# A change to a kernel

A Trainium2 kernel in raw Bass. Each change is traced through the code before it is run; then its result is given, and at the end why.

## The inputs

The reference program's inputs, by name, type and shape:

~~~text
x: float32 [12500, 64]
src: int32 [400000]
dst: int32 [400000]
edge_attr_64: float32 [400000, 64]
L0_gnn_W_lin: float32 [64, 64]
L0_gnn_b_lin: float32 [64]
L0_gnn_W1_agg: float32 [64, 16]
L0_gnn_W1_root: float32 [64, 16]
L0_gnn_b1: float32 [16]
L0_gnn_W2_agg: float32 [16, 64]
L0_gnn_W2_root: float32 [16, 64]
L0_gnn_b2: float32 [64]
L1_gnn_Wn: float32 [64, 64]
L1_gnn_bn: float32 [64]
L1_gnn_We1: float32 [64, 64]
L1_gnn_be1: float32 [64]
L1_gnn_We2: float32 [64, 64]
L1_gnn_be2: float32 [64]
L1_gnn_Wc: float32 [64, 64]
L1_gnn_bc: float32 [64]
L1_gnn_Wp: float32 [64, 64]
L1_gnn_bp: float32 [64]
~~~

## The kernel

This version passes the check below. Parts that the changes do not touch are left out, as marked.

~~~python
import concourse.bass as bass
import concourse.mybir as mybir
from contextlib import ExitStack
F32 = mybir.dt.float32
I32 = mybir.dt.int32
ALU = mybir.AluOpType
ACT = mybir.ActivationFunctionType
AX = mybir.AxisListType
P = 128
V = 12500
E = 400000
F = 64
H = 16
LOG2 = 0.6931471805599453
EPS = 1e-5
SLOTS = 25
EB = P * SLOTS
NB = E // EB
PAIRS = (SLOTS + 1) // 2
HALVES = ((0, 13), (13, SLOTS))
GROUPS = ((0, 4), (4, 7), (7, 10), (10, 13))
NG = len(GROUPS)
WIN = 128
NW = -(-V // WIN)
VP = NW * WIN
SUB = 125
NSUB = 4
CH = SUB * NSUB
NC = V // CH
assert NB * EB == E and NC * CH == V
MSG0 = 48
ONES_AT = 32
def gnn_kernel(nc, x, src, dst, edge, W_lin, b_lin, W1_agg, W1_root, b1, W2_agg, W2_root, b2,
               WnT, bn, We1T, be1, We2T, be2, WcT, bc, WpT, bp, out):
    ctx = ExitStack()
    with ctx:
        def sb(name, shape, dt=F32):
            return ctx.enter_context(nc.sbuf_tensor(name, shape, dt))
        def pb(name, shape):
            return ctx.enter_context(nc.psum_tensor(name, shape, F32))
        def sem(name):
            return ctx.enter_context(nc.semaphore(name))
        p1_table = nc.dram_tensor("p1_table", (V, H), F32).ap()
        h1_table = nc.dram_tensor("h1_table", (V, H), F32).ap()
        hn_table = nc.dram_tensor("hn_table", (V, F), F32).ap()
        src_v = src.rearrange("(n p j) -> n p j", p=P, j=SLOTS)
        dst_v = dst.rearrange("(n p j) -> p n j", p=P, j=SLOTS)
        edge_v = edge.rearrange("(n p j) f -> n p (j f)", p=P, j=SLOTS)
        def chunks(t):
            return t.rearrange("(c s q) f -> c q s f", s=NSUB, q=SUB)
        x_v, out_v = chunks(x), chunks(out)
        p1_v, h1_v, hn_v = chunks(p1_table), chunks(h1_table), chunks(hn_table)
        ident = sb("ident", [P, P])
        iota_i = sb("iota_i", [P, P], I32)
        iota_row = sb("iota_row", [P, WIN])
        win_base_i = sb("win_base_i", [P, NW], I32)
        win_base = sb("win_base", [P, NW])
        upto = sb("upto", [P, P])
        zeros = sb("zeros", [F, CH])
        ones_row = sb("ones_row", [1, P])
        ones_blk = sb("ones_blk", [F, P])
        w_lin = sb("w_lin", [F, F])
        w1a = sb("w1a", [F, H])
# ... lines 64 to 85 left out
        be2_wide = sb("be2_wide", [P, 8 * F])
        dst_f = sb("dst_f", [P, NB, SLOTS])
        dst_ext = sb("dst_ext", [P, 2, NB])
        ext_t = sb("ext_t", [NB, 2])
        ext_i = sb("ext_i", [NB, 2], I32)
        win_lo = sb("win_lo", [NB, 1])
        win_hi = sb("win_hi", [NB, 1])
        win_n = sb("win_n", [NB, 1])
        win_row = sb("win_row", [1, NB])
        visits = sb("visits", [1, 3 * NB], I32)
        src_i = [sb(f"src_i{u}", [P, SLOTS], I32) for u in range(2)]
        hot = [sb(f"hot{h}", [P, b - a, WIN]) for h, (a, b) in enumerate(HALVES)]
        big = sb("big", [P, 2, SLOTS * F])
        rows = [big[:, u, :].rearrange("p (j f) -> p j f", f=F) for u in range(2)]
        msgs = [big[:, u, 0:SLOTS * MSG0].rearrange("p (j f) -> p j f", f=MSG0) for u in range(2)]
        acc = sb("acc", [F, VP])
        shared = sb("shared", [P, V])
        hT = shared[0:H, :]
        XE = (SLOTS + 1) * F
        x_e = [shared[:, u * XE:(u + 1) * XE] for u in range(2)]
        xT_e, lg1, s1, gate_e, lg2 = (shared[:, k * XE:(k + 1) * XE] for k in range(2, 7))
        x1 = sb("x1", [SUB, NC * NSUB, F])
        x_n = [sb(f"x_n{b}", [SUB, NSUB, F]) for b in range(2)]
        nT = [sb(f"nT{b}", [F, CH]) for b in range(2)]
        nT2 = [sb(f"nT2_{b}", [F, CH]) for b in range(2)]
        h_chunk = [sb(f"h_chunk{b}", [H, CH]) for b in range(2)]
        inv_deg = sb("inv_deg", [H, CH])
        o_small = [sb(f"o_small{b}", [SUB, NSUB, H]) for b in range(2)]
        o_wide = [sb(f"o_wide{b}", [SUB, NSUB, F]) for b in range(2)]
        yv = [sb(f"yv{b}", [SUB, NSUB, F]) for b in range(2)]
        sq = sb("sq", [SUB, NSUB, F])
        st_sum = sb("st_sum", [SUB, NSUB])
        st_mean = sb("st_mean", [SUB, NSUB])
        st_var = [sb(f"st_var{b}", [SUB, NSUB]) for b in range(2)]
        st_rstd = [sb(f"st_rstd{b}", [SUB, NSUB]) for b in range(2)]
        x1_var = sb("x1_var", [SUB, NC * NSUB])
        x1_rstd = sb("x1_rstd", [SUB, NC * NSUB])
        bank = [pb(f"bank{i}", [P, 512]) for i in range(8)]
        waited = sem("waited")
        weights_in = sem("weights_in")
        dst_in = sem("dst_in")
        iotas = sem("iotas")
        consts = sem("consts")
        small = sem("small")
        ext_psum = sem("ext_psum")
        ext_sb = sem("ext_sb")
        visit_psum = sem("visit_psum")
        be2_psum = sem("be2_psum")
        setup_done = sem("setup_done")
        a_x_in = [sem(f"a_x_in{b}") for b in range(2)]
        a_xT_psum = sem("a_xT_psum")
        a_xT = sem("a_xT")
        a_h_psum = sem("a_h_psum")
        a_h = sem("a_h")
        a_p_psum = sem("a_p_psum")
        a_out = sem("a_out")
        a_root = sem("a_root")
        a_store = [sem(f"a_store{b}") for b in range(2)]
        loads = [(w_lin[:, :], W_lin), (w1a[:, :], W1_agg), (w1r[:, :], W1_root), (w2a[:, :], W2_agg),
                 (w2r[:, :], W2_root), (wn[:, :], WnT), (wc[:, 0:F], WcT), (wc[:, F:2 * F], WcT), (wp[:, :], WpT), (we2[:, :], We2T),
                 (c_lin[:, :], b_lin), (c_b1[:, :], b1), (c_bc[:, :], bc),
                 (c_be1[0:F, :], be1), (c_be1[F:P, :], be1),
# ... lines 148 to 150 left out
        ALL_IN = 16 * (len(loads) + len(corners))
        def chunks_of(eng, *stages):
            lags = [lag for _, lag in stages]
            since = 2 * -(-(max(lags) + 2) // 2)
            to = NC - NC % 2
            def step(t, g=None):
                for stage, lag in stages:
                    if g is None and not 0 <= t - lag < NC:
                        continue
                    if g is None:
                        stage(t - lag, (t - lag) // 2, (t - lag) % 2)
                    else:
                        stage(2 * g + (t - lag), g + (t - lag) // 2, (t - lag) % 2)
            for t in range(since):
                step(t)
            with eng.Fori(since // 2, to // 2) as g:
                for b in range(2):
                    step(b, g)
            for t in range(to, NC + max(lags)):
                step(t)
        def later(c):
            return not isinstance(c, int) or c >= 2
        def wait_chunk(eng, signal, c):
            eng.wait_ge(signal, c + 1)
        def wait_freed(eng, signal, c):
            if later(c):
                eng.wait_ge(signal, c - 1)
        def wait_stored(eng, stores, c, g, b):
            if later(c):
                eng.wait_ge(stores[b], 16 * g)
        def all_stored(eng, stores):
            eng.wait_ge(stores[0], 16 * (NC - NC // 2))
            eng.wait_ge(stores[1], 16 * (NC // 2))
        def features(ps):
            return ps[0:SUB, 0:NSUB * F].rearrange("q (s f) -> q s f", f=F)
        with nc.Block() as block:
            @block.sync
            def _(sp):
                def load_x(c, g, b):
                    wait_freed(sp, a_xT_psum, c)
                    sp.dma_start(x_n[b][:, :, :], x_v[c]).then_inc(a_x_in[b], 16)
                    if isinstance(c, int) and c == 1:
                        sp.dma_start(dst_f[:, :, :].bitcast(I32), dst_v).then_inc(dst_in, 16)
                def store_p1(c, g, b):
                    wait_chunk(sp, a_out, c)
                    sp.dma_start(p1_v[c], o_small[b][:, :, :]).then_inc(a_store[b], 16)
                chunks_of(sp, (load_x, 0), (store_p1, 2))
                all_stored(sp, a_store)
            @block.gpsimd
            def _(pool):
                pool.memset(ident[:, :], 0.0)
                pool.memset(upto[:, :], 1.0)
                pool.memset(zeros[:, :], 0.0)
                pool.memset(ones_row[:, :], 1.0)
                pool.memset(ones_blk[:, :], 1.0)
                pool.memset(we1_2[:, :], 0.0)
                pool.memset(we2_2[:, :], 0.0)
                pool.iota(iota_i[:, :], pattern=[[1, WIN]], base=0, channel_multiplier=0)
                pool.iota(win_base_i[:, :], pattern=[[WIN, NW]], base=0, channel_multiplier=0).then_inc(iotas, 1)
                pool.wait_ge(iotas, 1)
                pool.affine_select(out=ident[:, :], in_=ident[:, :], compare_op=ALU.not_equal, fill=1.0,
                                   base=0, pattern=[[-1, P]], channel_multiplier=1)
                pool.affine_select(out=upto[:, :], in_=upto[:, :], compare_op=ALU.is_ge, fill=0.0,
                                   base=0, pattern=[[1, P]], channel_multiplier=-1)
                pool.memset(acc[:, :], 0.0)
                pool.memset(big[:, :, :], 1.0).then_inc(consts, 1)
            @block.scalar
            def _(act):
                for tile, dram in loads:
                    act.dma_start(tile, dram).then_inc(weights_in, 16)
                act.wait_ge(iotas, 1)
                for tile, dram in corners:
                    act.dma_start(tile, dram).then_inc(weights_in, 16)
                act.wait_ge(weights_in, ALL_IN)
                def x_turned(c, g, b):
                    wait_chunk(act, a_xT_psum, c)
                    act.copy(nT[b][:, :], bank[b][0:F, 0:CH]).then_inc(a_xT, 1)
                def h0(c, g, b):
                    wait_chunk(act, a_h_psum, c)
                    wait_freed(act, a_p_psum, c)
                    act.activation(nT2[b][:, :], bank[2 + b][0:F, 0:CH], ACT.Identity,
                                   bias=c_lin[:, :]).then_inc(a_h, 1)
                chunks_of(act, (x_turned, 0), (h0, 1))
            @block.tensor
            def _(pe):
                pe.wait_ge(consts, 1)
                pe.wait_ge(weights_in, ALL_IN)
                def turn_x(c, g, b):
                    pe.wait_ge(a_x_in[b], 16 * (g + 1))
                    pe.sem_inc(waited, 1)
                    for s in range(NSUB):
                        last = pe.transpose(bank[b][0:F, s * SUB:(s + 1) * SUB], x_n[b][:, s, :],
                                            ident[0:SUB, 0:SUB])
                    last.then_inc(a_xT_psum, 1)
                def h0(c, g, b):
                    wait_chunk(pe, a_xT, c)
                    pe.sem_inc(waited, 1)
                    pe.matmul(bank[2 + b][0:F, 0:CH], w_lin[:, :], nT[b][:, :], start=True,
                              stop=True).then_inc(a_h_psum, 1)
                def products(c, g, b):
                    wait_chunk(pe, a_h, c)
                    wait_freed(pe, a_out, c)
                    pe.sem_inc(waited, 1)
                    for s in range(NSUB):
                        pe.matmul(bank[4 + b][0:SUB, s * H:(s + 1) * H], nT2[b][:, s * SUB:(s + 1) * SUB],
                                  w1a[:, :], start=True, stop=True)
                    pe.matmul(bank[6 + b][0:H, 0:CH], w1r[:, :], nT2[b][:, :], start=True,
                              stop=True).then_inc(a_p_psum, 1)
                chunks_of(pe, (turn_x, 0), (h0, 1), (products, 2))
                pe.wait_ge(small, 1)
                for k in range(2):
                    last = pe.transpose(bank[4][0:NB, k * P:(k + 1) * P], dst_ext[:, k, :], ident[:, :])
                last.then_inc(ext_psum, 1)
                pe.wait_ge(a_out, NC)
                pe.wait_ge(ext_sb, 1)
                pe.matmul(bank[5][0:1, 0:NB], win_n[:, :], upto[0:NB, 0:NB], start=True, stop=True)
                pe.matmul(bank[5][0:1, NB:2 * NB], win_n[:, :], ident[0:NB, 0:NB], start=True, stop=True)
                pe.matmul(bank[5][0:1, 2 * NB:3 * NB], win_lo[:, :], ident[0:NB, 0:NB], start=True,
                          stop=True).then_inc(visit_psum, 1)
                pe.matmul(bank[6][:, 0:F], be1_wide[:, :], we2[:, :], start=True, stop=False)
                pe.matmul(bank[6][:, 0:F], ones_row[:, :], r_be2[:, :], start=False,
                          stop=True).then_inc(be2_psum, 1)
            @block.vector
            def _(dve):
                dve.wait_ge(iotas, 1)
                dve.tensor_copy(iota_row[:, :], iota_i[:, :])
                dve.tensor_copy(win_base[:, :], win_base_i[:, :])
                dve.wait_ge(weights_in, ALL_IN)
                dve.wait_ge(consts, 1)
                dve.tensor_scalar(n_be1[:, :], c_be1[:, :], -1.0, None, ALU.mult)
                dve.tensor_scalar(n_bc[:, :], c_bc[:, :], -1.0, None, ALU.mult)
                dve.tensor_scalar(bc_off[:, :], c_bc[:, :], -LOG2, None, ALU.add)
                dve.tensor_scalar(be1_off[:, :], c_be1[0:F, :], -LOG2, None, ALU.add)
                dve.drain()
                dve.tensor_scalar(be1_wide[:, :], ones_blk[:, :], be1_off[:, :], None, ALU.mult)
                def out_p1(c, g, b):
                    wait_chunk(dve, a_p_psum, c)
                    wait_stored(dve, a_store, c, g, b)
                    dve.tensor_scalar(hT[:, bass.ds(c * CH, CH)], bank[6 + b][0:H, 0:CH], c_b1[:, :], None, ALU.add)
                    dve.tensor_copy(o_small[b][:, :, :],
                                    bank[4 + b][0:SUB, 0:NSUB * H].rearrange("q (s f) -> q s f", f=H)).then_inc(a_out, 1)
                chunks_of(dve, (out_p1, 0))
                dve.wait_ge(dst_in, 16)
                dve.tensor_copy(dst_f[:, :, :], dst_f[:, :, :].bitcast(I32))
                dve.drain()
                dve.tensor_reduce(dst_ext[:, 0, :], dst_f[:, :, :], AX.X, ALU.min)
                dve.tensor_reduce(dst_ext[:, 1, :], dst_f[:, :, :], AX.X, ALU.max).then_inc(small, 1)
                dve.wait_ge(ext_psum, 1)
                dve.tensor_reduce(ext_t[:, 0:1], bank[4][0:NB, 0:P], AX.X, ALU.min)
                dve.tensor_reduce(ext_t[:, 1:2], bank[4][0:NB, P:2 * P], AX.X, ALU.max)
                dve.drain()
                dve.tensor_copy(ext_i[:, :], ext_t[:, :])
                dve.drain()
                dve.tensor_single_scalar(ext_i[:, :], ext_i[:, :], WIN.bit_length() - 1, ALU.arith_shift_right)
                dve.drain()
                dve.tensor_copy(win_lo[:, :], ext_i[:, 0:1])
                dve.tensor_copy(win_hi[:, :], ext_i[:, 1:2])
                dve.drain()
                dve.scalar_tensor_tensor(win_n[:, :], win_hi[:, :], 1.0, win_lo[:, :], ALU.add,
                                         ALU.subtract).then_inc(ext_sb, 1)
                dve.wait_ge(visit_psum, 1)
                dve.tensor_copy(win_row[:, :], bank[5][0:1, NB:2 * NB])
                dve.tensor_copy(visits[:, NB:2 * NB], bank[5][0:1, 0:NB])
                dve.tensor_copy(visits[:, 2 * NB:3 * NB], bank[5][0:1, 2 * NB:3 * NB])
                dve.drain()
                dve.tensor_tensor(visits[:, 0:NB], bank[5][0:1, 0:NB], win_row[:, :], ALU.subtract)
                dve.wait_ge(be2_psum, 1)
                for k in range(8):
                    dve.tensor_copy(be2_wide[:, k * F:(k + 1) * F], bank[6][:, 0:F])
        def windows(eng, n, with_first):
            since = eng.value_load(visits[0:1, bass.ds(n, 1)], min_val=0, max_val=NB * NW - 1)
            to = eng.value_load(visits[0:1, bass.ds(n + NB, 1)], min_val=1, max_val=NB * NW)
            if not with_first:
                return since, to, None
            first = eng.value_load(visits[0:1, bass.ds(n + 2 * NB, 1)], min_val=0, max_val=NW - 1)
            return since, to, first
        def edge_phase(tag, table, buf, width, cols, with_edges):
# ... lines 328 to 347 left out
            def cols_of(q):
                a, b = GROUPS[q]
                return slice(a * P, b * P), (b - a) * P
            def blocks(eng, body):
                with eng.Fori(0, NB // 2) as g:
                    for u in range(2):
                        body(2 * g + u, g, u)
                body(NB - 1, NB // 2, 0)
            with nc.Block() as block:
                @block.sync
                def _(sp):
                    def body(n, g, u):
                        if with_edges:
                            sp.wait_ge(e_used, n + 1)
                            sp.dma_start(x_e[u][:, 0:SLOTS * F], edge_v[n]).then_inc(e_in[u], 16)
                        sp.wait_ge(block_used, n + 1)
                        sp.dma_start(src_i[u][:, :], src_v[n]).then_inc(idx_in[u], 16)
                    blocks(sp, body)
                @block.gpsimd
                def _(pool):
                    def body(n, g, u):
                        pool.wait_ge(block_used, n + 1)
                        pool.wait_ge(idx_in[u], 16 * (g + 1))
                        pool.sem_inc(waited, 1)
                        for j in range(SLOTS):
                            pool.indirect_dma_start(
                                buf[u][:, j, 0:width], None, table,
                                bass.IndirectOffsetOnAxis(ap=src_i[u][:, j:j + 1], axis=0),
                            ).then_inc(gathered[u], 16)
                    blocks(pool, body)
                @block.tensor
                def _(pe):
                    pe.sem_inc(block_used, 2)
                    if with_edges:
                        pe.sem_inc(e_used, 2)
                    pe.sem_inc(hot_used[0], 1)
                    pe.sem_inc(hot_used[1], 1)
                    def transposes(n, g, u, q):
                        if q == 0:
                            pe.wait_ge(e_in[u], 16 * (g + 1))
                        a, b = GROUPS[q]
                        for k in range(a, b):
                            last = pe.transpose(pX[q % 2][:, (k - a) * P:(k - a + 1) * P],
                                                x_e[u][:, k * P:(k + 1) * P], ident[:, :])
                        last.then_inc(xT_psum, 1)
                        if q == NG - 1:
                            pe.wait_ge(xT_psum, NG * n + NG)
                            pe.sem_inc(e_used, 1)
                    def first_layer(n, g, u):
                        transposes(n, g, u, 0)
                        for q in range(NG):
                            if q + 1 < NG:
                                transposes(n, g, u, q + 1)
                            cs, w = cols_of(q)
                            pe.wait_ge(xT_made, NG * n + q + 1)
                            pe.wait_ge(u_made, NG * n + q + 1)
                            pe.matmul(pZ[q][:, 0:w], we1_2[:, :], xT_e[:, cs], start=True,
                                      stop=True).then_inc(z1_psum, 1)
                    def second_layer(n):
                        for q, (a, b) in enumerate(GROUPS):
                            pe.wait_ge(s1_made, NG * n + q + 1)
                            for k in range(a, b):
                                last = pe.matmul(pZ[q][:, (k - a) * P:(k - a + 1) * P], s1[:, k * P:(k + 1) * P],
                                                 we2_2[:, :], start=True, stop=True)
                            last.then_inc(z2_psum, 1)
                    def add_up(n, g, u):
# ... lines 414 to 418 left out
                        with pe.Fori(since, to) as visit:
                            pe.wait_ge(acc_added, visit + 1)
                            for h, (a, b) in enumerate(HALVES):
# ... lines 422 to 425 left out
                                last.then_inc(hot_used[h], 1)
                        pe.drain().then_inc(block_used, 1)
                    def body(n, g, u):
                        if with_edges:
                            ahead = (n + 1, g + u, 1 - u)
                            first_layer(*ahead)
                            add_up(n, g, u)
                            second_layer(ahead[0])
                        else:
                            add_up(n, g, u)
# ... lines 436 to 442 left out
                if with_edges:
                    @block.scalar
                    def _(act):
                        act.preload_act_table_set("natural_log_exp_and_others")
                        def log_of(o, in_, bias, made):
                            if bias is None:
                                act.activation(o, in_, ACT.Abs)
                            else:
                                act.activation(o, in_, ACT.Abs, bias=bias)
                            act.drain()
                            act.activation(o, o, ACT.Exp, scale=-1.0)
                            act.drain()
                            act.activation(o, o, ACT.Ln, bias=1.0).then_inc(made, 1)
                        with act.Fori(0, NB) as n:
                            for q in range(NG):
                                cs, w = cols_of(q)
                                act.wait_ge(xT_psum, NG * n + q + 1)
                                act.copy(xT_e[:, cs], pX[q % 2][:, 0:w]).then_inc(xT_made, 1)
                            for q in range(NG):
                                cs, w = cols_of(q)
                                act.wait_ge(z1_psum, NG * n + q + 1)
                                log_of(lg1[:, cs], pZ[q][:, 0:w], c_be1[:, :], log1_made)
                            for q in range(NG):
                                cs, w = cols_of(q)
                                act.wait_ge(u_made, NG * n + q + NG + 1)
                                log_of(lg2[:, cs], gate_e[:, cs], None, log2_made)
                @block.vector
                def _(dve):
                    dve.sem_inc(acc_added, 1)
                    if with_edges:
                        dve.sem_inc(u_made, NG)
                    def edge_network(n):
                        for q in range(NG):
                            cs, w = cols_of(q)
                            dve.wait_ge(log1_made, NG * n + q + 1)
                            dve.scalar_tensor_tensor(s1[:, cs], pZ[q][:, 0:w], n_be1[:, :], lg1[:, cs],
                                                     ALU.max, ALU.add).then_inc(s1_made, 1)
                        for q in range(NG):
                            cs, w = cols_of(q)
                            dve.wait_ge(z2_psum, NG * n + q + 1)
                            dve.tensor_tensor(gate_e[:, cs], pZ[q][:, 0:w], be2_wide[:, 0:w],
                                              ALU.add).then_inc(u_made, 1)
                        for q in range(NG):
                            cs, w = cols_of(q)
                            dve.wait_ge(log2_made, NG * n + q + 1)
                            dve.scalar_tensor_tensor(gate_e[:, cs], gate_e[:, cs], 0.0, lg2[:, cs],
                                                     ALU.max, ALU.add)
                    def add_up(n, g, u):
                        if with_edges:
                            dve.wait_ge(gathered[u], 16 * SLOTS * (g + 1))
                            dve.sem_inc(waited, 1)
                            dve.drain()
                            h = big[:, u, :]
                            dve.scalar_tensor_tensor(h, gate_e[:, 0:SLOTS * F], -LOG2, h, ALU.add,
                                                     ALU.mult).then_inc(gated, 1)
                        since, to, first = windows(dve, n, True)
                        with dve.Fori(since, to) as visit:
                            window = nc.s_assert_within(
                                visit - since + first, 0, NW - 1,
                                skip_runtime_bounds_check_because="a visit's window is that of a dst")
                            for h, (a, b) in enumerate(HALVES):
                                dve.wait_ge(hot_used[h], visit + 1)
                                d = dst_f[:, bass.ds(n, 1), a:b].rearrange("p o j -> p (o j)")
                                dve.scalar_tensor_tensor(
                                    hot[h][:, :, :], d.unsqueeze(2).to_broadcast([P, b - a, WIN]),
                                    win_base[:, bass.ds(window, 1)],
                                    iota_row[:, :].unsqueeze(1).to_broadcast([P, b - a, WIN]),
                                    ALU.subtract, ALU.is_equal).then_inc(hot_made[h], 1)
                            dve.wait_ge(hot_used[1], visit + 2)
                            dve.wait_ge(acc_added, visit + 1)
                            a_w = acc[0:cols, bass.ds(window * WIN, WIN)]
                            dve.tensor_tensor(a_w, a_w, sums[0:cols, 0:WIN], ALU.add).then_inc(acc_added, 1)
                    def body(n, g, u):
                        add_up(n, g, u)
                        if with_edges:
                            edge_network(n + 1)
                    if with_edges:
                        edge_network(0)
                    with dve.Fori(0, NB // 2) as g:
                        for u in range(2):
                            body(2 * g + u, g, u)
                    add_up(NB - 1, NB // 2, 0)
        def wide(per_row):
            return per_row.unsqueeze(2).to_broadcast([SUB, NSUB, F])
        def norm_center(dve, y, var, var_made):
            dve.drain()
            dve.tensor_reduce(st_sum[:, :], y, AX.X, ALU.add)
            dve.drain()
            dve.tensor_scalar(st_mean[:, :], st_sum[:, :], 1.0 / F, None, ALU.mult)
            dve.drain()
            dve.tensor_tensor(y, y, wide(st_mean[:, :]), ALU.subtract)
            dve.drain()
            dve.tensor_tensor(sq[:, :, :], y, y, ALU.mult)
            dve.drain()
            dve.tensor_reduce(st_sum[:, :], sq[:, :, :], AX.X, ALU.add)
            dve.drain()
            dve.tensor_scalar(var, st_sum[:, :], 1.0 / F, EPS, ALU.mult, ALU.add).then_inc(var_made, 1)
        def inverse_root(act, o, var, made):
            act.activation(o, var, ACT.Ln)
            act.drain()
            act.activation(o, o, ACT.Exp, scale=-0.5).then_inc(made, 1)
        edge_phase("e1", p1_table, msgs, H, MSG0, False)
        b_pre = sem("b_pre")
        b_h = sem("b_h")
        b_h_psum = sem("b_h_psum")
        b_out = sem("b_out")
        b_store = [sem(f"b_store{b}") for b in range(2)]
        deg_rows = acc[ONES_AT:ONES_AT + H, :]
        with nc.Block() as block:
            @block.vector
            def _(dve):
                dve.tensor_scalar(deg_rows, deg_rows, 1.0, None, ALU.max)
                dve.drain()
                dve.reciprocal(deg_rows, deg_rows)
                def mean_and_root(c, g, b):
                    cs = bass.ds(c * CH, CH)
                    wait_freed(dve, b_h, c)
                    dve.sem_inc(waited, 1)
                    dve.drain()
                    dve.tensor_copy(inv_deg[:, :], acc[ONES_AT:ONES_AT + H, cs])
                    dve.drain()
                    dve.tensor_tensor(nT2[b][0:H, :], acc[0:H, cs], inv_deg[:, :], ALU.mult)
                    dve.drain()
                    dve.tensor_tensor(nT2[b][0:H, :], nT2[b][0:H, :], hT[:, cs], ALU.add).then_inc(b_pre, 1)
                def out_h1(c, g, b):
                    wait_chunk(dve, b_h_psum, c)
                    wait_stored(dve, b_store, c, g, b)
                    dve.sem_inc(waited, 1)
                    dve.tensor_copy(hT[:, bass.ds(c * CH, CH)], nT[b][0:H, :])
                    dve.tensor_copy(o_small[b][:, :, :],
                                    bank[b][0:SUB, 0:NSUB * H].rearrange("q (s f) -> q s f", f=H)).then_inc(b_out, 1)
                chunks_of(dve, (mean_and_root, 0), (out_h1, 2))
            @block.scalar
            def _(act):
                def h1(c, g, b):
                    wait_chunk(act, b_pre, c)
                    wait_freed(act, b_out, c)
                    act.activation(nT[b][0:H, :], nT2[b][0:H, :], ACT.Tanh).then_inc(b_h, 1)
                chunks_of(act, (h1, 0))
            @block.tensor
            def _(pe):
                def turn_h1(c, g, b):
                    wait_chunk(pe, b_h, c)
                    wait_freed(pe, b_out, c)
                    pe.sem_inc(waited, 1)
                    for s in range(NSUB):
                        last = pe.transpose(bank[b][0:SUB, s * H:(s + 1) * H], nT[b][0:H, s * SUB:(s + 1) * SUB],
                                            ident[0:H, 0:H])
                    last.then_inc(b_h_psum, 1)
                chunks_of(pe, (turn_h1, 0))
            @block.sync
            def _(sp):
                def store_h1(c, g, b):
                    wait_chunk(sp, b_out, c)
                    sp.dma_start(h1_v[c], o_small[b][:, :, :]).then_inc(b_store[b], 16)
                chunks_of(sp, (store_h1, 0))
                all_stored(sp, b_store)
            @block.gpsimd
            def _(pool):
                with pool.Fori(0, NC) as c:
                    wait_chunk(pool, b_pre, c)
                    pool.sem_inc(waited, 1)
                    pool.tensor_copy(acc[0:H, bass.ds(c * CH, CH)], zeros[0:H, :])
        edge_phase("e2", h1_table, msgs, H, H, False)
        c_mean = sem("c_mean")
        c_root = sem("c_root")
        c_o_psum = sem("c_o_psum")
        c_tanh = sem("c_tanh")
        c_var = sem("c_var")
        c_x_in = [sem(f"c_x_in{b}") for b in range(2)]
        with nc.Block() as block:
            @block.sync
            def _(sp):
                def load_x(c, g, b):
                    wait_freed(sp, c_var, c)
                    sp.dma_start(x_n[b][:, :, :], x_v[c]).then_inc(c_x_in[b], 16)
                chunks_of(sp, (load_x, 0))
            @block.vector
            def _(dve):
                def mean(c, g, b):
                    cs = bass.ds(c * CH, CH)
                    wait_freed(dve, c_o_psum, c)
                    dve.sem_inc(waited, 1)
                    dve.drain()
                    dve.tensor_copy(inv_deg[:, :], acc[ONES_AT:ONES_AT + H, cs])
                    dve.drain()
                    dve.tensor_tensor(nT2[b][0:H, :], acc[0:H, cs], inv_deg[:, :], ALU.mult).then_inc(c_mean, 1)
                def residual(c, g, b):
                    wait_chunk(dve, c_tanh, c)
                    dve.wait_ge(c_x_in[b], 16 * (g + 1))
                    y = x1[:, bass.ds(c * NSUB, NSUB), :]
                    dve.tensor_tensor(y, yv[b][:, :, :], x_n[b][:, :, :], ALU.add)
                    norm_center(dve, y, x1_var[:, bass.ds(c * NSUB, NSUB)], c_var)
                chunks_of(dve, (mean, 0), (residual, 1))
            @block.gpsimd
            def _(pool):
                def copies(c, g, b):
                    wait_freed(pool, c_o_psum, c)
                    pool.sem_inc(waited, 1)
                    pool.tensor_copy(h_chunk[b][:, :], hT[:, bass.ds(c * CH, CH)]).then_inc(c_root, 1)
                    wait_chunk(pool, c_mean, c)
                    pool.sem_inc(waited, 1)
                    pool.tensor_copy(acc[:, bass.ds(c * CH, CH)], zeros[:, :])
                chunks_of(pool, (copies, 0))
            @block.scalar
            def _(act):
                def o_tanh(c, g, b):
                    wait_chunk(act, c_o_psum, c)
                    wait_freed(act, c_var, c)
                    act.activation(yv[b][:, :, :], features(bank[b]), ACT.Tanh).then_inc(c_tanh, 1)
                chunks_of(act, (o_tanh, 0))
            @block.tensor
            def _(pe):
                def products(c, g, b):
                    wait_chunk(pe, c_mean, c)
                    wait_chunk(pe, c_root, c)
                    wait_freed(pe, c_tanh, c)
                    pe.sem_inc(waited, 1)
                    for s in range(NSUB):
                        o = bank[b][0:SUB, s * F:(s + 1) * F]
                        pe.matmul(o, nT2[b][0:H, s * SUB:(s + 1) * SUB], w2a[:, :], start=True, stop=False)
                        pe.matmul(o, h_chunk[b][:, s * SUB:(s + 1) * SUB], w2r[:, :], start=False, stop=False)
                        last = pe.matmul(o, ones_row[:, 0:SUB], r_b2[:, :], start=False, stop=True)
                    last.then_inc(c_o_psum, 1)
                chunks_of(pe, (products, 0))
        f_rstd = sem("f_rstd")
        f_x1 = sem("f_x1")
# ... lines 670 to 674 left out
        with nc.Block() as block:
            @block.scalar
            def _(act):
                inverse_root(act, x1_rstd[:, :], x1_var[:, :], f_rstd)
                def x1_turned(c, g, b):
                    wait_chunk(act, f_xT_psum, c)
                    act.copy(nT[b][:, :], bank[b][0:F, 0:CH]).then_inc(f_xT, 1)
                def out_hn(c, g, b):
                    wait_chunk(act, f_hn_psum, c)
                    wait_stored(act, f_store, c, g, b)
                    act.copy(o_wide[b][:, :, :], features(bank[2 + b])).then_inc(f_out, 1)
                chunks_of(act, (x1_turned, 0), (out_hn, 1))
            @block.vector
            def _(dve):
                dve.wait_ge(f_rstd, 1)
                def divide(c, g, b):
                    y = x1[:, bass.ds(c * NSUB, NSUB), :]
                    dve.tensor_tensor(y, y, wide(x1_rstd[:, bass.ds(c * NSUB, NSUB)]), ALU.mult)
                    wait_freed(dve, f_xT_psum, c)
                    if later(c):
                        dve.sem_inc(waited, 1)
                    dve.drain()
                    dve.tensor_copy(yv[b][:, :, :], y).then_inc(f_x1, 1)
                chunks_of(dve, (divide, 0))
            @block.tensor
            def _(pe):
                def turn_x1(c, g, b):
                    wait_chunk(pe, f_x1, c)
                    wait_freed(pe, f_xT, c)
                    pe.sem_inc(waited, 1)
                    for s in range(NSUB):
                        last = pe.transpose(bank[b][0:F, s * SUB:(s + 1) * SUB], yv[b][:, s, :],
                                            ident[0:SUB, 0:SUB])
                    last.then_inc(f_xT_psum, 1)
                def products(c, g, b):
                    wait_chunk(pe, f_xT, c)
                    wait_freed(pe, f_out, c)
                    pe.sem_inc(waited, 1)
                    for s in range(NSUB):
                        o = bank[2 + b][0:SUB, s * F:(s + 1) * F]
                        pe.matmul(o, nT[b][:, s * SUB:(s + 1) * SUB], wn[:, :], start=True, stop=False)
                        last = pe.matmul(o, ones_row[:, 0:SUB], r_bn[:, :], start=False, stop=True)
                    last.then_inc(f_hn_psum, 1)
                chunks_of(pe, (turn_x1, 0), (products, 1))
            @block.sync
            def _(sp):
                def store_hn(c, g, b):
                    wait_chunk(sp, f_out, c)
                    sp.dma_start(hn_v[c], o_wide[b][:, :, :]).then_inc(f_store[b], 16)
                chunks_of(sp, (store_hn, 0))
                all_stored(sp, f_store)
            @block.gpsimd
            def _(pool):
                for u in range(2):
                    pool.memset(x_e[u][:, SLOTS * F:], 0.0)
# ... lines 730 to 739 left out
        with nc.Block() as block:
            @block.tensor
            def _(pe):
                def first(c, g, b):
                    wait_freed(pe, d_s, c)
                    pe.matmul(bank[b][:, 0:CH], wc[:, :], acc[:, bass.ds(c * CH, CH)], start=True,
                              stop=True).then_inc(d_c_psum, 1)
                def second(c, g, b):
                    wait_chunk(pe, d_s, c)
                    wait_freed(pe, d_y, c)
                    pe.sem_inc(waited, 1)
                    for s in range(NSUB):
                        o = bank[2 + b][0:SUB, s * F:(s + 1) * F]
                        pe.matmul(o, nT[b][:, s * SUB:(s + 1) * SUB], wp[:, :], start=True, stop=False)
                        last = pe.matmul(o, ones_row[:, 0:SUB], r_bp[:, :], start=False, stop=True)
                    last.then_inc(d_o_psum, 1)
                chunks_of(pe, (first, 0), (second, 1))
            @block.scalar
            def _(act):
                act.preload_act_table_set("natural_log_exp_and_others")
                def log(c, g, b):
                    wait_chunk(act, d_c_psum, c)
                    wait_freed(act, d_s, c)
                    act.activation(nT2[b][:, :], bank[b][0:F, 0:CH], ACT.Abs, bias=c_bc[:, :])
                    act.drain()
                    act.activation(nT2[b][:, :], nT2[b][:, :], ACT.Exp, scale=-1.0)
                    act.drain()
                    act.activation(nT2[b][:, :], nT2[b][:, :], ACT.Ln, bias=1.0).then_inc(d_log, 1)
                def root(c, g, b):
                    wait_chunk(act, d_var, c)
                    wait_freed(act, d_out, c)
                    inverse_root(act, st_rstd[b][:, :], st_var[b][:, :], d_rstd)
                chunks_of(act, (log, 0), (root, 2))
            @block.vector
            def _(dve):
                def softplus(c, g, b):
                    wait_chunk(dve, d_log, c)
                    wait_freed(dve, d_o_psum, c)
                    dve.scalar_tensor_tensor(nT[b][:, :], bank[b][0:F, 0:CH], n_bc[:, :], nT2[b][:, :], ALU.max,
                                             ALU.add)
                    dve.drain()
                    dve.tensor_scalar(nT[b][:, :], nT[b][:, :], bc_off[:, :], None, ALU.add).then_inc(d_s, 1)
                def residual(c, g, b):
                    wait_chunk(dve, d_o_psum, c)
                    dve.tensor_tensor(yv[b][:, :, :], features(bank[2 + b]), x1[:, bass.ds(c * NSUB, NSUB), :],
                                      ALU.add).then_inc(d_y, 1)
                    norm_center(dve, yv[b][:, :, :], st_var[b][:, :], d_var)
                def divide(c, g, b):
                    wait_chunk(dve, d_rstd, c)
                    wait_stored(dve, d_store, c, g, b)
                    dve.tensor_tensor(o_wide[b][:, :, :], yv[b][:, :, :], wide(st_rstd[b][:, :]),
                                      ALU.mult).then_inc(d_out, 1)
                chunks_of(dve, (softplus, 0), (divide, 2), (residual, 1))
            @block.sync
            def _(sp):
                def store_out(c, g, b):
                    wait_chunk(sp, d_out, c)
                    sp.dma_start(out_v[c], o_wide[b][:, :, :]).then_inc(d_store[b], 16)
                chunks_of(sp, (store_out, 0))
                all_stored(sp, d_store)
_INS = ["x", "src", "dst", "edge", "W_lin", "b_lin", "W1_agg", "W1_root", "b1", "W2_agg", "W2_root", "b2",
        "WnT", "bn", "We1T", "be1", "We2T", "be2", "WcT", "bc", "WpT", "bp"]
def kernel(x, src, dst, edge_attr_64, L0_gnn_W_lin, L0_gnn_b_lin, L0_gnn_W1_agg, L0_gnn_W1_root, L0_gnn_b1,
# ... lines 803 to 807 left out
    def col(a):
        return np.asarray(a).reshape(-1, 1)
    def row(a):
        return np.asarray(a).reshape(1, -1)
    def turned(a):
        return np.asarray(a).T
# ... lines 814 to 819 left out
    for name, value in zip(_INS, values):
        a = np.ascontiguousarray(value)
        arrays[f"in_{name}"] = a
        args.append(nc.dram_tensor(f"in_{name}", a.shape, mybir.dt.from_np(a.dtype), kind="ExternalInput").ap())
    args.append(nc.dram_tensor("out_dram", (V, F), F32, kind="ExternalOutput").ap())
# ... lines 825 to 828 left out
~~~

## The check

Each version is built for the chip and then run in the instruction-level simulator with its race detector on. The run must end, and the outputs must be finite and agree with the reference within bounds. A version can fail by a data race, a semaphore race, a deadlock, NaN or inf, wrong values, a read of memory that it has not written, or a refusal by the build. The simulator fills memory that was never written with NaN and refuses most reads of bytes that still belong to an earlier tile.

## Change 1, to the kernel above

~~~diff
--- before.py
+++ after.py
@@ -43,12 +43,16 @@
         p1_table = nc.dram_tensor("p1_table", (V, H), F32).ap()
         h1_table = nc.dram_tensor("h1_table", (V, H), F32).ap()
         hn_table = nc.dram_tensor("hn_table", (V, F), F32).ap()
+        deg_dram = nc.dram_tensor("deg_dram", (2, VP), F32).ap()
         src_v = src.rearrange("(n p j) -> n p j", p=P, j=SLOTS)
         dst_v = dst.rearrange("(n p j) -> p n j", p=P, j=SLOTS)
         edge_v = edge.rearrange("(n p j) f -> n p (j f)", p=P, j=SLOTS)
         def chunks(t):
             return t.rearrange("(c s q) f -> c q s f", s=NSUB, q=SUB)
-        x_v, out_v = chunks(x), chunks(out)
+        out_v = chunks(out)
+        x_all = x.rearrange("(t q) f -> q t f", q=SUB)
+        X_PARTS = 5
+        X_TILES = NC * NSUB // X_PARTS
         p1_v, h1_v, hn_v = chunks(p1_table), chunks(h1_table), chunks(hn_table)
         ident = sb("ident", [P, P])
         iota_i = sb("iota_i", [P, P], I32)
@@ -110,6 +114,7 @@
         nT2 = [sb(f"nT2_{b}", [F, CH]) for b in range(2)]
         h_chunk = [sb(f"h_chunk{b}", [H, CH]) for b in range(2)]
         inv_deg = sb("inv_deg", [H, CH])
+        deg_wide = sb("deg_wide", [P, NW])
         o_small = [sb(f"o_small{b}", [SUB, NSUB, H]) for b in range(2)]
         o_wide = [sb(f"o_wide{b}", [SUB, NSUB, F]) for b in range(2)]
         yv = [sb(f"yv{b}", [SUB, NSUB, F]) for b in range(2)]
@@ -132,7 +137,8 @@
         visit_psum = sem("visit_psum")
         be2_psum = sem("be2_psum")
         setup_done = sem("setup_done")
-        a_x_in = [sem(f"a_x_in{b}") for b in range(2)]
+        a_x_in = sem("a_x_in")
+        a_x_chunk = sem("a_x_chunk")
         a_xT_psum = sem("a_xT_psum")
         a_xT = sem("a_xT")
         a_h_psum = sem("a_h_psum")
@@ -186,15 +192,15 @@
         with nc.Block() as block:
             @block.sync
             def _(sp):
-                def load_x(c, g, b):
-                    wait_freed(sp, a_xT_psum, c)
-                    sp.dma_start(x_n[b][:, :, :], x_v[c]).then_inc(a_x_in[b], 16)
-                    if isinstance(c, int) and c == 1:
+                for k in range(X_PARTS):
+                    sp.dma_start(x1[:, k * X_TILES:(k + 1) * X_TILES, :],
+                                 x_all[:, k * X_TILES:(k + 1) * X_TILES, :]).then_inc(a_x_in, 16)
+                    if k == 0:
                         sp.dma_start(dst_f[:, :, :].bitcast(I32), dst_v).then_inc(dst_in, 16)
                 def store_p1(c, g, b):
                     wait_chunk(sp, a_out, c)
                     sp.dma_start(p1_v[c], o_small[b][:, :, :]).then_inc(a_store[b], 16)
-                chunks_of(sp, (load_x, 0), (store_p1, 2))
+                chunks_of(sp, (store_p1, 0))
                 all_stored(sp, a_store)
             @block.gpsimd
             def _(pool):
@@ -214,6 +220,13 @@
                                    base=0, pattern=[[1, P]], channel_multiplier=-1)
                 pool.memset(acc[:, :], 0.0)
                 pool.memset(big[:, :, :], 1.0).then_inc(consts, 1)
+                def x_chunk(c, g, b):
+                    wait_freed(pool, a_xT_psum, c)
+                    if later(c):
+                        pool.sem_inc(waited, 1)
+                    pool.tensor_copy(x_n[b][:, :, :], x1[:, bass.ds(c * NSUB, NSUB), :]).then_inc(a_x_chunk, 1)
+                pool.wait_ge(a_x_in, 16 * X_PARTS)
+                chunks_of(pool, (x_chunk, 0))
             @block.scalar
             def _(act):
                 for tile, dram in loads:
@@ -236,7 +249,7 @@
                 pe.wait_ge(consts, 1)
                 pe.wait_ge(weights_in, ALL_IN)
                 def turn_x(c, g, b):
-                    pe.wait_ge(a_x_in[b], 16 * (g + 1))
+                    wait_chunk(pe, a_x_chunk, c)
                     pe.sem_inc(waited, 1)
                     for s in range(NSUB):
                         last = pe.transpose(bank[b][0:F, s * SUB:(s + 1) * SUB], x_n[b][:, s, :],
@@ -257,11 +270,11 @@
                     pe.matmul(bank[6 + b][0:H, 0:CH], w1r[:, :], nT2[b][:, :], start=True,
                               stop=True).then_inc(a_p_psum, 1)
                 chunks_of(pe, (turn_x, 0), (h0, 1), (products, 2))
+                pe.wait_ge(a_out, NC)
                 pe.wait_ge(small, 1)
                 for k in range(2):
                     last = pe.transpose(bank[4][0:NB, k * P:(k + 1) * P], dst_ext[:, k, :], ident[:, :])
                 last.then_inc(ext_psum, 1)
-                pe.wait_ge(a_out, NC)
                 pe.wait_ge(ext_sb, 1)
                 pe.matmul(bank[5][0:1, 0:NB], win_n[:, :], upto[0:NB, 0:NB], start=True, stop=True)
                 pe.matmul(bank[5][0:1, NB:2 * NB], win_n[:, :], ident[0:NB, 0:NB], start=True, stop=True)
@@ -283,6 +296,11 @@
                 dve.tensor_scalar(be1_off[:, :], c_be1[0:F, :], -LOG2, None, ALU.add)
                 dve.drain()
                 dve.tensor_scalar(be1_wide[:, :], ones_blk[:, :], be1_off[:, :], None, ALU.mult)
+                dve.wait_ge(dst_in, 16)
+                dve.tensor_copy(dst_f[:, :, :], dst_f[:, :, :].bitcast(I32))
+                dve.drain()
+                dve.tensor_reduce(dst_ext[:, 0, :], dst_f[:, :, :], AX.X, ALU.min)
+                dve.tensor_reduce(dst_ext[:, 1, :], dst_f[:, :, :], AX.X, ALU.max).then_inc(small, 1)
                 def out_p1(c, g, b):
                     wait_chunk(dve, a_p_psum, c)
                     wait_stored(dve, a_store, c, g, b)
@@ -290,11 +308,6 @@
                     dve.tensor_copy(o_small[b][:, :, :],
                                     bank[4 + b][0:SUB, 0:NSUB * H].rearrange("q (s f) -> q s f", f=H)).then_inc(a_out, 1)
                 chunks_of(dve, (out_p1, 0))
-                dve.wait_ge(dst_in, 16)
-                dve.tensor_copy(dst_f[:, :, :], dst_f[:, :, :].bitcast(I32))
-                dve.drain()
-                dve.tensor_reduce(dst_ext[:, 0, :], dst_f[:, :, :], AX.X, ALU.min)
-                dve.tensor_reduce(dst_ext[:, 1, :], dst_f[:, :, :], AX.X, ALU.max).then_inc(small, 1)
                 dve.wait_ge(ext_psum, 1)
                 dve.tensor_reduce(ext_t[:, 0:1], bank[4][0:NB, 0:P], AX.X, ALU.min)
                 dve.tensor_reduce(ext_t[:, 1:2], bank[4][0:NB, P:2 * P], AX.X, ALU.max)
@@ -547,13 +560,19 @@
         b_h_psum = sem("b_h_psum")
         b_out = sem("b_out")
         b_store = [sem(f"b_store{b}") for b in range(2)]
-        deg_rows = acc[ONES_AT:ONES_AT + H, :]
+        b_deg_out = sem("b_deg_out")
+        b_deg_in = sem("b_deg_in")
+        b_inv = sem("b_inv")
+        b_inv_out = sem("b_inv_out")
+        b_inv_in = sem("b_inv_in")
         with nc.Block() as block:
             @block.vector
             def _(dve):
-                dve.tensor_scalar(deg_rows, deg_rows, 1.0, None, ALU.max)
+                dve.wait_ge(b_deg_in, 16)
+                dve.tensor_scalar(deg_wide[:, :], deg_wide[:, :], 1.0, None, ALU.max)
                 dve.drain()
-                dve.reciprocal(deg_rows, deg_rows)
+                dve.reciprocal(deg_wide[:, :], deg_wide[:, :]).then_inc(b_inv, 1)
+                dve.wait_ge(b_inv_in, 16)
                 def mean_and_root(c, g, b):
                     cs = bass.ds(c * CH, CH)
                     wait_freed(dve, b_h, c)
@@ -592,6 +611,13 @@
                 chunks_of(pe, (turn_h1, 0))
             @block.sync
             def _(sp):
+                sp.dma_start(deg_dram[0:1, :], acc[ONES_AT:ONES_AT + 1, :]).then_inc(b_deg_out, 16)
+                sp.wait_ge(b_deg_out, 16)
+                sp.dma_start(deg_wide[:, :], deg_dram[0, :].rearrange("(p w) -> p w", p=P)).then_inc(b_deg_in, 16)
+                sp.wait_ge(b_inv, 1)
+                sp.dma_start(deg_dram[1, :].rearrange("(p w) -> p w", p=P), deg_wide[:, :]).then_inc(b_inv_out, 16)
+                sp.wait_ge(b_inv_out, 16)
+                sp.dma_start(acc[ONES_AT:ONES_AT + H, :], deg_dram[1:2, :].to_broadcast([H, VP])).then_inc(b_inv_in, 16)
                 def store_h1(c, g, b):
                     wait_chunk(sp, b_out, c)
                     sp.dma_start(h1_v[c], o_small[b][:, :, :]).then_inc(b_store[b], 16)
@@ -609,14 +635,7 @@
         c_o_psum = sem("c_o_psum")
         c_tanh = sem("c_tanh")
         c_var = sem("c_var")
-        c_x_in = [sem(f"c_x_in{b}") for b in range(2)]
         with nc.Block() as block:
-            @block.sync
-            def _(sp):
-                def load_x(c, g, b):
-                    wait_freed(sp, c_var, c)
-                    sp.dma_start(x_n[b][:, :, :], x_v[c]).then_inc(c_x_in[b], 16)
-                chunks_of(sp, (load_x, 0))
             @block.vector
             def _(dve):
                 def mean(c, g, b):
@@ -629,9 +648,8 @@
                     dve.tensor_tensor(nT2[b][0:H, :], acc[0:H, cs], inv_deg[:, :], ALU.mult).then_inc(c_mean, 1)
                 def residual(c, g, b):
                     wait_chunk(dve, c_tanh, c)
-                    dve.wait_ge(c_x_in[b], 16 * (g + 1))
                     y = x1[:, bass.ds(c * NSUB, NSUB), :]
-                    dve.tensor_tensor(y, yv[b][:, :, :], x_n[b][:, :, :], ALU.add)
+                    dve.tensor_tensor(y, yv[b][:, :, :], y, ALU.add)
                     norm_center(dve, y, x1_var[:, bass.ds(c * NSUB, NSUB)], c_var)
                 chunks_of(dve, (mean, 0), (residual, 1))
             @block.gpsimd
~~~

### Trace

1. Hunks, in order.
   - `deg_dram` (2, VP) is a new DRAM tensor. `x_v` is replaced by `x_all`, with `X_PARTS = 5` and `X_TILES`.
   - `deg_wide` [128, NW] is a new SBUF tensor.
   - `a_x_in` becomes one semaphore; `a_x_chunk` is new.
   - Phase A, sync: five DMAs fill `x1`, the `dst` load follows the first, and `store_p1` has lag 0.
   - Phase A, Pool: `x_chunk` copies `x1` to `x_n[b]`.
   - Phase A, PE: `turn_x` waits on `a_x_chunk`, and `wait_ge(a_out, NC)` moves above the `dst_ext` transposes into bank 4.
   - Phase A, DVE: the `dst_f` cast and reductions move ahead of `out_p1`.
   - Phase B: five semaphores; the reciprocal of the degrees goes through DRAM and `deg_wide`.
   - Phase C: the reload of `x_n` and `c_x_in` go; `residual` adds into `x1` in place.

2. Shapes of the x load. NC = 12500/500 = 25, so NC*NSUB = 100 and `X_TILES` = 20; five parts cover tiles 0..99. `x_all` puts row t*125+q at [q, t]. The old `x_v[c]` put row c*500+s*125+q at [q, s], which is t = 4c+s. `x1[:, bass.ds(c * NSUB, NSUB), :]` starts at 4c, so the same rows arrive; chunk 24 takes tiles 96..99.

3. Can the Pool read `x1` before all parts land? Five DMAs share `a_x_in`, and the Trainium skill (DMA: Bandwidth & Descriptors) warns that early engine completions of a later DMA can fill the count of an earlier one. The only wait is `pool.wait_ge(a_x_in, 16 * X_PARTS)`, that is 80, the sum of every increment. No subset reaches 80, so the warning does not bite.

4. `x_chunk` trips. One stage with lag 0 gives since = 2 and to = 24: t = 0, 1 unrolled, g = 1..11 in the loop, t = 24 at the tail. Chunks 0 and 1 need no free slot. Chunk 2 waits `a_xT_psum` >= 1, so the transposes of chunk 0 have left `x_n[0]`. Chunk 13 waits 12, chunk 11 done; chunk 24 waits 23, chunk 22 done. The slot is free each time.

5. The reader: `wait_chunk(pe, a_x_chunk, c)` waits c+1. Could a later copy's increment meet it first? The Trainium skill (GPSIMD Engine Reference) says an instruction completes when all eight cores are done and each core takes its instructions in sequence, so copy c+1 cannot complete before copy c. Both operands are SBUF fp32 on 125 partitions, legal for the Pool.

6. Is bank[b] still free for `turn_x`, now that its wait changed? At step t PE has already passed `h0(t-2)` in step t-1, whose `wait_chunk(pe, a_xT, c)` asks t-1, so ScalarE has finished copying chunk t-2 out of bank[b]. The order does not rest on the deleted wait.

7. Sync queue in phase A. The x and dst DMAs wait on nothing. `store_p1` now runs over t = 0, 1, then 2..23, then 24, each after `a_out` >= c+1. DVE waits `16 * g` on `a_store[b]`: chunk 2 waits 16 after one even store, chunk 24 waits 192 after twelve. `all_stored` asks 208 and 192, matching 13 and 12 stores. Removing `load_x` took away only its wait on `a_xT_psum`, which step 4 restores on the Pool.

8. The moved reductions. DVE waits `dst_in` 16, from a DMA that depends on nothing, so no cycle forms. The cast, a drain and both reductions follow. `small` no longer implies that `out_p1` has ended. Does PE then overwrite bank 4 while DVE reads products there? `pe.wait_ge(a_out, NC)` now stands before the transposes into `bank[4][0:NB, ...]`; at 25 the last `o_small` copy has been made. Bank 5 and bank 6 are used after the same wait. DVE reaches `ext_psum` only after all 25 `out_p1`, so PE and DVE do not wait on each other.

9. Phase B sizes. NW = 98, VP = 12544 = 128*98, so `(p w) -> p w` fits `deg_wide` exactly. The first DMA moves one row of 50176 bytes from partition 32 to `deg_dram[0:1, :]`. `acc` was zeroed across all VP columns by `pool.memset(acc[:, :], 0.0)`, so the columns past 12500 are written too; a zero count becomes 1 under `ALU.max`, and no infinity arises.

10. Are rows 32..47 of `acc` equal, so that row 32 may stand for all? `big` was set to 1.0 and the first edge phase gathers only into columns 0:16 of each 48-wide message. Columns 16..47 stay 1.0, and `sums[0:cols]` with cols 48 yields the same count in each. Lines of PE's `add_up` are left out, and nothing is assumed of them beyond the printed widths. The broadcast therefore restores the values the old in-place reciprocal left.

11. Phase B order. Chain: row out, `wait_ge(b_deg_out, 16)`, load `deg_wide`, DVE `wait_ge(b_deg_in, 16)`, max, drain, reciprocal with `b_inv`, sync `wait_ge(b_inv, 1)`, store row 1, `wait_ge(b_inv_out, 16)`, broadcast to `acc[32:48]`, DVE `wait_ge(b_inv_in, 16)`. Each semaphore has one DMA or instruction behind it. Both DRAM read-after-write pairs are held by a full count, which the DMA page requires even on one queue. The write to `acc` row 32 comes after its read completed. The chain has no cycle, and `store_h1` starts after it.

12. Does something touch `acc[32:48]` during the broadcast? The Pool zeroes only `acc[0:H]`, and after `b_pre`, which DVE gives only past `b_inv_in`. `mean_and_root` reads rows 32..47 after that wait too. The broadcast source repeats its single row with step 0, which the DMA page permits for a source; the destination names each element once.

13. The first sync DMA reads `acc` written by DVE in the edge block; is that ordered? No semaphore is printed between them, only the end of one `nc.Block()` and the start of the next. The Trainium skill does not say what a block's end does. The printed design leans on it for a cross-engine handoff: the later `inverse_root(act, x1_rstd[:, :], x1_var[:, :], f_rstd)` reads DVE's `x1_var` from the previous block without a wait. The producer here is likewise an engine instruction, not an outstanding DMA. This stays a small residue.

14. Phase C. `dve.tensor_tensor(y, yv[b][:, :, :], y, ALU.add)` reads x from `x1`, landed in phase A before the Pool proceeded; nothing printed writes `x1` between. Each element is read and written at its own place, and `norm_center` opens with a drain. `yv[b]` remains guarded by `c_tanh` and `wait_freed(act, c_var, c)`. `x_n` has no reader left here, and `c_x_in` goes with its last printed wait.

15. Space: SBUF growth is 392 bytes per partition. The large tensors (`shared` 50000, `acc` 50176, `x1` 25600, `big` and `hot` 12800 each, `dst_f` 12500) come to 163876 bytes, and the smaller printed ones to roughly 30 KiB, below the usable 208 KiB. Semaphores rise by three.

16. Weighing: no fault was reached. The riskiest new access is the DMA broadcast into `acc[ONES_AT:ONES_AT + H, :]`, closed by `dve.wait_ge(b_inv_in, 16)` and, against its own earlier read, by `sp.wait_ge(b_deg_out, 16)`. The forecast is a pass, with the block boundary of step 13 as the remaining doubt.

Verdict before the run: it passes the check (chance of passing: 87 in 100).

### Result

The version passed the check.

## Why change 1 passed

A near version failed with a data race:

~~~text
PsumBankConflict: PSUM bank conflict (core 0): DVE READ(bank4) and the earlier PE WRITE(bank4) both use PSUM bank 4, partitions 0-31, and nothing orders them: the earlier instruction is PE instruction #252 and engine DVE is only synchronized with PE instructions through #250.
Prior Instruction I-369 :  PE Matmult out=[dt.float32@bank4_set+128:[[512, 125], [1, 128]]] in=[dt.float32@ident_set:[[128, 128], [1, 128]], dt.float32@dst_ext_set+125:[[250, 128], [1, 125]]] start_tensor_calc=True stop_tensor_calc=True is_transpose=True tile_size=(128, 128) tile_position=(0, 0)  update:S[ext_psum]++1
[cut]
~~~

From that version to this one:

~~~diff
--- before.py
+++ after.py
@@ -271,9 +271,9 @@
                               stop=True).then_inc(a_p_psum, 1)
                 chunks_of(pe, (turn_x, 0), (h0, 1), (products, 2))
+                pe.wait_ge(a_out, NC)
                 pe.wait_ge(small, 1)
                 for k in range(2):
                     last = pe.transpose(bank[4][0:NB, k * P:(k + 1) * P], dst_ext[:, k, :], ident[:, :])
                 last.then_inc(ext_psum, 1)
-                pe.wait_ge(a_out, NC)
                 pe.wait_ge(ext_sb, 1)
                 pe.matmul(bank[5][0:1, 0:NB], win_n[:, :], upto[0:NB, 0:NB], start=True, stop=True)
~~~

The weakest place is PSUM bank 4. The change moves the `dst_f` cast and both reductions ahead of `chunks_of(dve, (out_p1, 0))`, so `small` can reach 1 before any `out_p1` has read its products. In the old kernel `small` came from DVE after all 25 `out_p1`, and that order alone kept the transposes off bank 4.

What replaces it is `pe.wait_ge(a_out, NC)`, now placed before the two transposes into `bank[4][0:NB, ...]`. `a_out` rides on the `o_small` copy that reads `bank[4 + b]`, so at 25 the last read has ended.

The near version differs only in having this wait after the transposes. Its message names the PE transpose with input `dst_ext_set+125`, the k = 1 one, against a DVE read of bank 4; DVE was synchronized with PE only through #250, before #252. The DVE instruction is not named; it is likely the `o_small` copy of chunk 24, which uses bank 4.

The rule comes from the PSUM page and the message: two engines on one bank and quadrant need an order between them, whatever the columns.

The trace in hindsight. The forecast was right. Step 8 decided it: it says "`small` no longer implies that `out_p1` has ended" and closes bank 4 with the moved wait, the very line the near version has only after the transposes. Recounted: 5 × 16 = 80; 208 and 192; 98 × 128 = 12544; 163876 bytes; seven semaphores added, four removed.

Step 16 names the broadcast as riskiest; the near run shows the bank 4 order breaking. Step 10 leans on PE lines of `add_up` that are left out; the pass supports its equal rows. Step 13 guessed at the block boundary; the checker accepts that handoff, which settles nothing about the chip.

To carry over. When a producer is moved earlier on its engine, list what its semaphore also implied about work that used to precede it. For a PSUM bank reused by PE, find the wait that still covers the last read, and check that it stands before the first new write.
